# A change to a kernel

A Trainium2 kernel in raw Bass. Each change is traced through the code before it is run; then its result is given, and at the end why.

## The inputs

The reference program's inputs, by name, type and shape:

~~~text
L0_attn_a_x: float32 [8, 512, 128]
L0_attn_a_W_K: float32 [16, 64, 128]
L0_attn_a_W_Q: float32 [16, 64, 128]
L0_attn_a_W_V: float32 [16, 64, 128]
L0_attn_a_W_O: float32 [128, 1024]
L0_attn_b_attn_norm_w: float32 [128]
L0_attn_b_Wq: float32 [128, 1024]
L0_attn_b_Wk: float32 [128, 1024]
L0_attn_b_Wv: float32 [128, 1024]
L0_attn_b_Wo: float32 [1024, 128]
L0_attn_b_attn_out_norm_w: float32 [128]
L0_attn_b_mlp_norm_w: float32 [128]
L0_attn_b_Wgate: float32 [128, 512]
L0_attn_b_Wup: float32 [128, 512]
L0_attn_b_Wdown: float32 [512, 128]
L0_ffn_gamma: float32 [128]
L0_ffn_beta: float32 [128]
L0_ffn_Wr: float32 [128, 8]
L0_ffn_br: float32 [8]
L0_ffn_W1: float32 [8, 128, 512]
L0_ffn_b1: float32 [8, 512]
L0_ffn_W2: float32 [8, 512, 128]
L0_ffn_b2: float32 [8, 128]
~~~

## The kernel

This version passes the check below. Parts that the changes do not touch are left out, as marked.

~~~python
import concourse.bass as bass
from concourse import mybir
from contextlib import ExitStack, contextmanager
f32 = mybir.dt.float32
bf16 = mybir.dt.bfloat16
f32r = mybir.dt.float32r
u32 = mybir.dt.uint32
i32 = mybir.dt.int32
ALU = mybir.AluOpType
ACT = mybir.ActivationFunctionType
AX = mybir.AxisListType
P = 128
B, T, D = 8, 512, 128
NT = T // P
EPS = 1e-5
START = 8
MASKED = -1e10
HUGE = 3e38
HA, DHA = 16, 64
ND = HA * NT
HB, DB = 8, 128
INTER = 512
E, F = 8, 512
FC = F // P
TOP = 2
BLK = 256
BT = BLK // P
MAX_BLOCKS = B * T // BLK
W = D + 2
REGION = B * T + BLK
def build_hybrid(nc, x, W_K, W_Q, W_V, W_O, attn_norm_w, Wq, Wk, Wv, Wo, out_norm_w, mlp_norm_w,
                 Wgate, Wup, Wdown, gamma, beta, Wr, br, W1, b1, W2, b2, out):
    root = ExitStack()
    with root:
        def sb(name, shape, dt=f32, at=root):
            return at.enter_context(nc.sbuf_tensor(name, shape, dt))
        def sem(name, at=root):
            if at is root:
                return at.enter_context(nc.semaphore(name))
# ... lines 40 to 49 left out
        bank = [root.enter_context(nc.psum_tensor(f"bank{k}", [P, 512], f32)) for k in range(8)]
        x_sb = sb("x_sb", [P, (B + 1) * NT, D])
        z_sb = sb("z_sb", [P, (B + 1) * NT, D])
        A_hi, A_lo = sb("A_hi", [P, HB, D], f32r), sb("A_lo", [P, HB, D], f32r)
        WVO_hi, WVO_lo = sb("WVO_hi", [P, HB, DB + D], f32r), sb("WVO_lo", [P, HB, DB + D], f32r)
        Wo_sb = sb("Wo_sb", [P, HB, D])
# ... lines 56 to 59 left out
        W2_sb = sb("W2_sb", [P, E, FC, D])
# ... lines 61 to 65 left out
        gamma_col, beta_col, attn_norm_col, out_norm_col, mlp_norm_col = (
            cols[:, E * FC + k:E * FC + k + 1] for k in range(5))
        moe_const = sb("moe_const", [P, E, D])
# ... lines 69 to 71 left out
        fill = sb("fill", [P, BT, W])
# ... lines 73 to 76 left out
        run_bf = sb("run_bf", [P, E], bf16)
        ones_bf = sb("ones_bf", [P, P], bf16)
        before_bf = sb("before_bf", [P, P], bf16)
        ident = sb("ident", [P, P])
# ... lines 81 to 83 left out
        half = sb("half", [P, NT])
        eps = sb("eps", [P, NT])
        per_dim = sb("per_dim", [P, NT])
        unit = sb("unit", [P, NT])
        ones = sb("ones", [E, P])
# ... lines 89 to 91 left out
        Wq_sb, Wk_sb = z_sb[:, 0:HB, :], z_sb[:, HB:2 * HB, :]
        Wv_sb = z_sb[:, 3 * HB:4 * HB, :].rearrange("p h v -> p (h v)")
        b2_sb = sb("b2_sb", [E, D])
        s_store = sem("s_store")
        s_lin = sem("s_lin")
# ... lines 97 to 104 left out
        class Startup:
            CONSTS = 21
            BANKS = (4, 5, 6, 7, 2, 3, 2, 3)
# ... lines 108 to 178 left out
            def turn(self, pe, job):
# ... lines 180 to 184 left out
                for m in range(4):
                    c = 4 * k + m
                    mm = nc.tensor.transpose(bank[self.BANKS[job]][:, m * P:(m + 1) * P],
# ... lines 188 to 194 left out
            def high(self, act, job):
                w, k = divmod(job, 2)
                dst = (WQT_hi, WKT_hi, WVT_hi, WOT_sb)[w]
# ... lines 198 to 201 left out
            def lower(self, dve, job):
                w, k = divmod(job, 2)
                lo, hi = ((WQT_lo, WQT_hi), (WKT_lo, WKT_hi), (WVT_lo, WVT_hi))[w]
                four = slice(4 * k, 4 * k + 4)
# ... lines 206 to 214 left out
        LN, LN_LN, RMS = range(3)
        class Ahead:
            def __init__(self, name, at, kind, src, scale, bias, want_sum=False, want_htok=False,
                         in_place=False, split=False, whole=True, bankT=bank[0]):
# ... lines 219 to 237 left out
                self.pool_step = sem(name + "_pool_step", at)
                self.rstd = sem(name + "_rstd_ready", at)
# ... lines 240 to 246 left out
                self.of_pool = (self.pool_step, self.rstd, self.sum, self.htok)
            def tiles(self, b, where=None):
                return (self.src if where is None else where)[:, bass.ds(b * NT, NT), :]
            def dve_stats(self, dve, b, u):
                for t in range(NT):
                    nc.vector.bn_stats(self.bn[:, u, t, :],
                                       self.src[:, bass.ds(b * NT + t, 1), :]).then_inc(self.stats, 1)
                dve.wait_ge(self.stats, START + b * NT + NT)
                dve.sem_inc(self.counted, 1)
# ... lines 256 to 311 stand in the diff
                        nc.vector.tensor_scalar(self.xn_sb[:, u, t:t + 1, 0:D], tile, self.power[:, u, 5, t:t + 1], None,
                                                ALU.mult).then_inc(self.xn, 1)
                        continue
                    mean = self.mv[:, u, t, 0:1]
# ... lines 316 to 321 stand in the diff
                                                ALU.mult, ALU.subtract).then_inc(self.y, 1)
            def pool_finish(self, pool, b, u):
                pool.wait_ge(self.xn, START + b * NT + NT)
                if self.want_sum:
                    nc.gpsimd.tensor_tensor(self.sum_sb[:, u, :, :], self.tiles(b, x_sb), self.tiles(b),
                                            ALU.add).then_inc(self.sum, 1)
                if self.want_htok:
                    nc.gpsimd.tensor_tensor(self.htok_sb[:, u, :, :], self.xn_sb[:, u, :, :],
                                            wn_sb[:, :].unsqueeze(1).to_broadcast([P, NT, D]),
                                            ALU.mult).then_inc(self.htok, 1)
            def pe_transpose(self, pe, b, u):
                pe.wait_ge(self.xn, START + b * NT + NT)
                for t in range(NT):
                    mm = nc.tensor.transpose(self.bankT[:, t * P:(t + 1) * P], self.xn_sb[:, u, t, 0:D], ident[:, :])
                mm.then_inc(self.tr, 1)
            def act_evacuate(self, act, b, u, done):
                act.wait_ge(self.tr, START + b + 1)
                for out in ([self.hi] if self.split else []) + ([self.xnT] if self.whole else []):
                    if self.bias is not None:
                        ins = nc.scalar.activation(out[:, u, :], self.bankT[:, :], ACT.Identity, bias=self.bias,
                                                   scale=self.scale)
                    else:
                        ins = nc.scalar.activation(out[:, u, :], self.bankT[:, :], ACT.Copy, scale=self.scale)
# ... lines 345 to 380 left out
        class Route:
# ... lines 382 to 427 left out
            def pe_logits(self, pe, b, u):
                pe.wait_ge(self.xnT_ready, START + b + 1)
                pe.wait_ge(self.slot_ready, START + b)
                for t in range(NT):
                    mm = nc.tensor.matmul(self.bankR[:, t * E:(t + 1) * E], self.norm.xnT[:, u, t * P:(t + 1) * P],
# ... lines 433 to 529 left out
            def pool_scatter_one(self, pool, u, t, k):
                pool.indirect_dma_start(
                    xg, bass.IndirectOffsetOnAxis(ap=self.slot[:, u, t, k:k + 1], axis=0),
                    self.norm.xn_sb[:, u, t, :], None).then_inc(self.scattered[u], 16)
# ... lines 534 to 538 left out
        class Folding:
            def __init__(self, at, free, scratch):
                self.WqT, self.WkT = free[:, 0:HB, :], free[:, HB:2 * HB, :]
                self.WvT = scratch
                self.rb1 = sb("rb1", [P, E, FC, E], at=at)
                self.c = sb("c_sb", [E, D], at=at)
                self.b2_c = sb("b2_c", [E, D], at=at)
                self.const = sb("const_e", [E, D], at=at)
                self.diag = z_sb[0:E, 2 * HB:2 * HB + E, :]
                self.product, self.copied = sem("fold_product", at), sem("fold_copied", at)
                self.rb1_clear, self.rb1_ready = sem("rb1_clear", at), sem("rb1_ready", at)
                self.c_done, self.c_ready, self.csum_done = sem("c_done", at), sem("c_ready", at), sem("csum_done", at)
# ... lines 551 to 629 stand in the diff
                dve.wait_ge(self.rb1_clear, 1)
# ... lines 631 to 674 stand in the diff
                self.over = sb(name + "_x_over", [P, E, MAX_BLOCKS], at=at)
                self.nblocks = sb(name + "_x_nblocks", [P, E], at=at)
                self.fillf = sb(name + "_x_fillf", [P, E], at=at)
                self.counted, self.plan_step = sem(name + "_x_counted", at), sem(name + "_x_plan_step", at)
                self.plan_ready = sem(name + "_x_plan_ready", at)
                self.filled = [sem(f"{name}_x_filled_{of}", at) for of in ("sp", "act")]
# ... lines 681 to 705 left out
            def each_block(self, eng, body, before=None):
# ... lines 707 to 713 left out
                for e in range(E):
                    with eng.Fori(0, n[e]) as i:
                        k, k16 = eng.snap(count), eng.snap(dmas)
                        body(e, i * BLK + e * REGION, k, k16)
                        eng.reg_add(count, count, 1)
                        eng.reg_add(dmas, dmas, 16)
                return eng.snap(count), eng.snap(dmas)
            def pe_count(self, pe, route):
                pe.wait_ge(route.run_ready, START + 2 * B + 2)
                pe.wait_ge(route.slot_ready, START + B)
                nc.tensor.matmul(bank[7][:, 0:E], ones_bf[:, :], run_bf[:, :], start=True,
                                 stop=True).then_inc(self.counted, 1)
            def dve_plan(self, dve):
                dve.wait_ge(self.counted, 1)
                nc.vector.tensor_copy(self.counts[:, :], bank[7][:, 0:E]).then_inc(self.plan_step, 1)
                dve.wait_ge(self.plan_step, 1)
                nc.vector.tensor_tensor(self.fillf[:, :], self.counts[:, :], region_at[:, :],
                                        ALU.add).then_inc(self.plan_step, 1)
                nc.vector.tensor_tensor(self.over[:, :, :],
                                        self.counts[:, :].unsqueeze(2).to_broadcast([P, E, MAX_BLOCKS]),
                                        full_blocks[:, :].unsqueeze(1).to_broadcast([P, E, MAX_BLOCKS]),
                                        ALU.is_gt).then_inc(self.plan_step, 1)
                dve.wait_ge(self.plan_step, 3)
                nc.vector.tensor_copy(fill_at[:, :], self.fillf[:, :]).then_inc(self.plan_ready, 1)
                nc.vector.tensor_reduce(self.nblocks[:, :], self.over[:, :, :], AX.X,
                                        ALU.add).then_inc(self.plan_step, 1)
# ... lines 740 to 745 stand in the diff
                    first = eng.value_load(fill_at[0:1, e:e + 1], min_val=e * REGION, max_val=e * REGION + B * T)
                    eng.dma_start(xg[bass.ds(first, BLK), :].rearrange("(t p) d -> p t d", p=P),
                                  fill[:, :, :]).then_inc(filled, 16)
            def sp_work(self, sp, route):
                begin(sp, self.loaded)
                def load(row, k):
                    sp.wait_ge(self.transposed, k)
                    sp.wait_ge(self.next_token_ready, k)
# ... lines 754 to 761 stand in the diff
                load(0, end)
            def pe_work(self, pe):
                begin(pe, self.transposed, *self.up_done, self.down_done)
                pe.wait_ge(self.plan_ready, 2)
                def transpose(k, k16):
                    pe.wait_ge(self.loaded, k16 + 16)
                    pe.wait_ge(self.xbT_ready, k)
                    for t in range(BT):
                        mm = nc.tensor.transpose(self.bankX[:, t * P:(t + 1) * P], self.xb[:, t, 0:D], ident[:, :])
                    mm.then_inc(self.transposed, 1)
                def expert(e, row, k, k16):
# ... lines 773 to 779 left out
                    for t in range(BT):
                        for c in range(FC):
                            if t == 0:
                                pe.wait_ge(self.hid_ready[c], k + 1)
                            mm = nc.tensor.matmul(self.bankY[:, t * D:(t + 1) * D], self.hid[:, c, t * P:(t + 1) * P],
# ... lines 785 to 845 left out
        with stage() as st:
            PAIRS, HALVES = HA // 2, HA
# ... lines 848 to 862 left out
            folding = Folding(st, free, prob[:, 1, :, :].rearrange("p a s -> p (a s)")[:, 0:HB * D]
                              .rearrange("p (h e) -> p h e", e=D))
            experts = Experts("f1", st, hid=prob[:, 0, :, :].rearrange("p a s -> p (a s)")[:, 0:FC * BLK]
# ... lines 866 to 883 left out
            X_ADD, ROUTE_STATS, ROUTE_RSTD, ROUTE_NORM, ROUTE_TR, ROUTE_LOGITS, ROUTE_RANK = 3, 4, 5, 7, 9, 11, 15
# ... lines 885 to 896 left out
            with nc.Block() as block:
                @block.tensor
                def _(pe):
# ... lines 900 to 914 left out
                    def scores(b, n):
                        g = n // 2
                        for which in ("big", "small"):
# ... lines 918 to 923 left out
                            for left, right in ((K_hi, Q_hi), (K_hi, Q_lo), (K_lo, Q_hi)):
                                for a in range(2):
                                    r = slice(DHA * a, DHA * a + DHA)
                                    mm = nc.tensor.matmul(bankS[which][a][:, 0:width[i]], left[r, g % 2, tile],
# ... lines 928 to 931 left out
                    def PV(b, m):
# ... lines 933 to 938 left out
                        for which in ("big", "small"):
                            for a in range(2):
                                heads = slice(DHA * a, DHA * a + DHA)
                                mm = nc.tensor.matmul(bankZ[heads, 0:width[tiles_of(m)[which]]],
# ... lines 943 to 948 left out
                    def out_of(b, g):
# ... lines 950 to 952 left out
                        for i in range(NT):
                            mm = nc.tensor.matmul(bankO[:, i * D:(i + 1) * D], zT[:, g % 2, i * P:(i + 1) * P],
# ... lines 955 to 1005 left out
                    pe.wait_ge(startup.const, startup.CONSTS)
# ... lines 1007 to 1020 left out
                    pe.wait_ge(v_ready, START + 1)
# ... lines 1022 to 1024 left out
                    each_row(pe, row)
                    PV(B - 1, HALVES - 2)
# ... lines 1027 to 1040 stand in the diff
                    begin(act, xnT_ready, q_hi_ready, k_hi_ready, v_ready, prob_ready, zT_ready, *route.of_act)
                    startup.act_small(act)
                    act.wait_ge(startup.const, startup.CONSTS)
                    nc.scalar.activation(warm[:, :], half[:, :], ACT.Exp)
                    for job in range(4):
                        startup.high(act, job)
# ... lines 1047 to 1049 left out
                    def evac_Q(b, g):
                        act.wait_ge(q_done, START + b * PAIRS + g + 1)
                        nc.scalar.activation(Q_hi[:, g % 2, :], bankQ[:, :], ACT.Copy).then_inc(q_hi_ready, 1)
                    def evac_K(b, g):
                        act.wait_ge(k_done, START + b * PAIRS + g + 1)
                        nc.scalar.activation(K_hi[:, g % 2, :], bankK[:, :], ACT.Copy).then_inc(k_hi_ready, 1)
                    def evac_V(b, quarter, part):
                        act.wait_ge(v_done, START + b * PAIRS + 2 * quarter + part + 1)
                        if quarter >= 2 or not is_row(b, 0):
                            act.wait_ge(Vs_ready, START + b * HALVES + 4 * (quarter - 1))
                        nc.scalar.activation(V_sb[:, quarter % 2, 2 * part:2 * part + 2, :],
                                             bankK[:, :].rearrange("p (t d) -> p t d", t=2),
                                             ACT.Copy).then_inc(v_ready, 1)
# ... lines 1063 to 1065 left out
                    def row(b, u):
                        first, last = is_row(b, 0), is_row(b, B - 1)
                        for n in range(HALVES):
# ... lines 1069 to 1096 left out
                            elif n == 1 and not first:
                                evac_z(b - 1, PAIRS - 1)
# ... lines 1099 to 1101 left out
                    evac_V(0, 0, 1)
                    startup.high(act, 6)
# ... lines 1104 to 1113 stand in the diff
                    begin(dve, masked, q_ready, k_ready, rinv_ready, x_done, *ahead.of_dve, *route.of_dve)
                    route.dve_begin(dve)
# ... lines 1116 to 1125 left out
                    def low_Q(b, g):
                        dve.wait_ge(q_hi_ready, START + b * PAIRS + g + 1)
                        nc.vector.tensor_tensor(Q_lo[:, g % 2, :], bankQ[:, :], Q_hi[:, g % 2, :],
                                                ALU.subtract).then_inc(q_ready, 1)
                    def low_K(b, g):
                        dve.wait_ge(k_hi_ready, START + b * PAIRS + g + 1)
# ... lines 1132 to 1190 left out
                    low_K(0, 0)
                    each_row(dve, row)
# ... lines 1193 to 1204 stand in the diff
                def _(pool):
                    begin(pool, Vs_ready, *ahead.of_pool, *route.of_pool)
                    startup.pool(pool)
                    ahead.pool_rstd(pool, 0, 0)
                    prime(pool, *route.scattered)
                    def scale_V(b, m):
                        quarter, small, big = m // 4, tiles_of(m)["small"], tiles_of(m)["big"]
                        pair = slice(2 * DHA * (m // 2 % 2), 2 * DHA * (m // 2 % 2) + 2 * DHA)
                        pool.wait_ge(v_ready, START + b * PAIRS + 2 * quarter + 2)
                        pool.wait_ge(rinv_ready, START + b * HALVES + m + 1)
                        nc.gpsimd.tensor_tensor(
# ... lines 1216 to 1218 left out
                            ALU.mult).then_inc(Vs_ready, 1)
                    def row(b, u):
                        first, last = is_row(b, 0), is_row(b, B - 1)
                        scatter_too = not first and not is_row(b, 1)
                        for n in range(HALVES):
                            if n >= 1:
                                scale_V(b, n - 1)
                            elif not first:
                                scale_V(b - 1, HALVES - 1)
# ... lines 1228 to 1236 stand in the diff
                                    route.pool_may_scatter(pool, b - 2)
# ... lines 1238 to 1251 stand in the diff
            def __init__(self, name, at, ring):
                self.ring = ring
# ... lines 1254 to 1307 left out
        def linear_attention_stage():
            with stage() as st:
# ... lines 1310 to 1322 left out
                bankJ, bankA, bankY, bankO = bank[0], bank[1], bank[2:4], bank[4:8]
# ... lines 1324 to 1330 left out
                dim_eps_ready = sem("b_dim_eps_ready", st)
# ... lines 1332 to 1338 stand in the diff
                def head_of_job(s):
                    return (s + 4) % HB
                with nc.Block() as block:
                    @block.tensor
                    def _(pe):
                        begin(pe, G_done, C_done, att_done, y_done, o_done, ahead.tr)
                        def project_G(q, u, h):
                            matmul3(bankJ[:, :], A_hi[:, h, :], A_lo[:, h, :], ahead.hi[:, u, :],
                                    ahead.lo[:, u, :]).then_inc(G_done, 1)
                        def gram(u):
                            for j in range(NT - 1):
                                mm = nc.tensor.matmul(
# ... lines 1351 to 1354 left out
                            mm.then_inc(C_done, 1)
# ... lines 1356 to 1364 left out
                        def values(b, u, s):
                            g, i = group_chunk(s)
                            ps = bankY[s % 2]
                            four = ps[:, :].rearrange("p (h i) -> p h i", i=P)
# ... lines 1369 to 1377 left out
                        def outputs(b, s):
                            g, i = group_chunk(s)
                            pe.wait_ge(y_ready, START + b * NS + s + 1)
                            for pair in range(2):
                                pe.wait_ge(added, START + (b * NS + s - 2) * 4 + 2 * pair + 2)
                                for m in (2 * pair, 2 * pair + 1):
                                    h, cols_of_m = 4 * g + m, slice(m % 2 * (DB + D), (m % 2 + 1) * (DB + D))
                                    mm = matmul3(bankO[s % 2 * 2 + pair][:, cols_of_m],
# ... lines 1386 to 1429 left out
                    def _(act):
# ... lines 1431 to 1444 left out
                        def square(b, s):
                            for m in range(4):
                                if m % 2 == 0:
                                    act.wait_ge(o_done, START + (b * NS + s) * 2 + m // 2 + 1)
                                ins = nc.scalar.activation(
# ... lines 1450 to 1487 left out
                    def _(pool):
# ... lines 1489 to 1494 left out
                        def root(b, s):
                            n = b * NS + s
                            pool.wait_ge(squares, START + n + 1)
                            nc.gpsimd.tensor_tensor(ms[:, s % 2, :], ss[:, s % 2, :], dim_eps[:, :],
                                                    ALU.add).then_inc(pool_root, 1)
                            pool.wait_ge(pool_root, START + n + 1)
                            nc.gpsimd.tensor_tensor(ro[:, s % 2, :], ms[:, s % 2, :], half[:, :],
                                                    ALU.pow).then_inc(root_ready, 1)
                        def row(b, u):
                            first, last = is_row(b, 0), is_row(b, B - 1)
                            for s in range(NS):
# ... lines 1506 to 1509 left out
                                if s == HTOK_AT and not last:
                                    if not first:
# ... lines 1512 to 1521 stand in the diff
                    @block.vector
# ... lines 1523 to 1608 left out
        def mlp_stage():
            with stage() as st:
# ... lines 1611 to 1617 left out
                experts = Experts("f2", st)
# ... lines 1619 to 1630 left out
                with nc.Block() as block:
                    @block.tensor
                    def _(pe):
                        begin(pe, gate_done, up_done, row_done, ahead.tr, *route.of_pe)
                        ahead.pe_transpose(pe, 0, 0)
                        def row(b, u):
# ... lines 1637 to 1652 left out
                            for t in range(NT):
                                for c in range(C):
                                    mm = nc.tensor.matmul(bankD[u][:, t * D:(t + 1) * D],
# ... lines 1656 to 1670 left out
                    def _(act):
# ... lines 1672 to 1674 left out
                        def row(b, u):
# ... lines 1676 to 1681 left out
                            if not is_row(b, 0):
                                route.norm.act_evacuate(act, b - 1, 1 - u, route.xnT_ready)
                                route.act_exp(act, b - 1, 1 - u)
                            nc.scalar.activation(warm[:, :], half[:, :], ACT.Silu)
                            ahead.act_evacuate(act, b + 1, 1 - u, xnT_ready)
# ... lines 1687 to 1693 stand in the diff
                        begin(dve, act_ready, x_done, *ahead.of_dve, *route.of_dve)
# ... lines 1695 to 1697 left out
                        def route_stats(b, u):
                            dve.wait_ge(x_done, START + b + 1)
                            dve.sem_inc(x_complete, 1)
                            route.norm.dve_stats(dve, b, u)
# ... lines 1702 to 1708 left out
                        def row(b, u):
# ... lines 1710 to 1732 left out
                            nc.vector.tensor_tensor(x_sb[:, bass.ds(b * NT, NT), :], ahead.sum_sb[:, u, :, :],
                                                    bankD[u][:, :].rearrange("p (t e) -> p t e", e=D),
                                                    ALU.add).then_inc(x_done, 1)
# ... lines 1736 to 1741 left out
                        route.dve_rmax(dve, B - 1, 1)
                        route.dve_shift(dve, B - 1, 1)
                        route_select(B - 1, 1)
                        route_place(B - 1, 1)
                        experts.dve_plan(dve)
                        experts.dve_work(dve)
                    @block.gpsimd
                    def _(pool):
                        begin(pool, *ahead.of_pool, *route.of_pool)
                        ahead.pool_rstd(pool, 0, 0)
                        ahead.pool_finish(pool, 0, 0)
                        prime(pool, *route.scattered)
                        def row(b, u):
                            early = is_row(b, 0) or is_row(b, 1)
                            if not is_row(b, 0):
                                route.norm.pool_rstd(pool, b - 1, 1 - u)
                            ahead.pool_rstd(pool, b + 1, 1 - u)
# ... lines 1759 to 1762 left out
                        route.norm.pool_rstd(pool, B - 1, 1)
                        route.pool_scatter(pool, B - 2, 0)
                        route.pool_scatter(pool, B - 1, 1)
# ... lines 1766 to 1772 stand in the diff
        combine_stage()
# ... lines 1774 to 1793 left out
~~~

## The check

Each version is built for the chip and then run in the instruction-level simulator with its race detector on. The run must end, and the outputs must be finite and agree with the reference within bounds. A version can fail by a data race, a semaphore race, a deadlock, NaN or inf, wrong values, a read of memory that it has not written, or a refusal by the build. The simulator fills memory that was never written with NaN and refuses most reads of bytes that still belong to an earlier tile. The race detector takes semaphore waits and drains, with what follows from them, as order. Queue order serves between TensorE's matmuls and transposes, except in the row-tile case below; on another engine it does not order a compute instruction's write after an earlier compute instruction's read, whatever the distance. It also counts as data races, when nothing orders them, two engines on one PSUM bank and 32-partition quadrant, reads included; two matmuls from different row tiles of one tiling mode into one bank and quadrant; and two Pool instructions in which different Q7 cores both read or both write the same 16 partitions, the cores being counted from each operand's start partition. A wait on an engine's compute instruction covers its earlier compute instructions. Most reads of SBUF or PSUM bytes last written under another tensor's name are refused, padding included.

## Change 1, to the kernel above

~~~diff
--- before.py
+++ after.py
@@ -256,56 +256,43 @@
                 for t in range(NT):
                     nc.vector.bn_aggr(self.mv[:, u, t, :], self.bn[:, u, t, :]).then_inc(self.moments, 1)
             def pool_rstd(self, pool, b, u):
-                self.pool_rstd_first(pool, b, u)
-                if self.kind == LN_LN:
-                    self.pool_rstd_second(pool, b, u)
-            def pool_chain(self, pool, b, done):
-                per_row = {LN: 1, LN_LN: 7 if self.in_place else 5, RMS: 3}[self.kind]
-                done = [done]
-                def then_next(ins):
-                    done[0] += 1
-                    ins.then_inc(self.pool_step, 1)
-                    pool.wait_ge(self.pool_step, START + b * per_row + done[0])
-                return then_next, done
-            def pool_rstd_first(self, pool, b, u):
                 pw = [self.power[:, u, k, :] for k in range(8)]
                 mean, var = self.mv[:, u, :, 0], self.mv[:, u, :, 1]
-                TT = nc.gpsimd.tensor_tensor
-                then_next, done = self.pool_chain(pool, b, 0)
+                TT, TS = nc.gpsimd.tensor_tensor, nc.gpsimd.tensor_scalar
                 pool.wait_ge(self.moments, START + b * NT + NT)
                 if self.kind == RMS:
-                    then_next(TT(pw[1], mean, mean, ALU.mult))
-                    then_next(TT(pw[2], pw[1], var, ALU.add))
-                    then_next(TT(pw[3], pw[2], eps[:, :], ALU.add))
+                    TT(pw[1], mean, mean, ALU.mult).then_inc(self.pool_step, 1)
+                    pool.wait_ge(self.pool_step, START + 3 * b + 1)
+                    TT(pw[2], pw[1], var, ALU.add).then_inc(self.pool_step, 1)
+                    pool.wait_ge(self.pool_step, START + 3 * b + 2)
+                    TT(pw[3], pw[2], eps[:, :], ALU.add).then_inc(self.pool_step, 1)
+                    pool.wait_ge(self.pool_step, START + 3 * b + 3)
                     TT(pw[5], pw[3], half[:, :], ALU.pow).then_inc(self.rstd, 1)
                     return
-                then_next(TT(pw[1], var, eps[:, :], ALU.add))
                 if self.kind == LN:
+                    TT(pw[1], var, eps[:, :], ALU.add).then_inc(self.pool_step, 1)
+                    pool.wait_ge(self.pool_step, START + b + 1)
                     TT(pw[5], pw[1], half[:, :], ALU.pow).then_inc(self.rstd, 1)
                     return
-                then_next(TT(pw[0], pw[1], half[:, :], ALU.pow))
-            def pool_rstd_second(self, pool, b, u):
-                pw = [self.power[:, u, k, :] for k in range(8)]
-                mean, var = self.mv[:, u, :, 0], self.mv[:, u, :, 1]
-                TT = nc.gpsimd.tensor_tensor
-                then_next, done = self.pool_chain(pool, b, 2)
+                TT(pw[2], var, eps[:, :], ALU.add).then_inc(self.pool_step, 1)
+                TS(pw[3], var, 1.0 + EPS, EPS * EPS, ALU.mult, ALU.add).then_inc(self.pool_step, 1)
+                pool.wait_ge(self.pool_step, START + 2 * b + 2)
+                TT(self.power[:, u, 4:6, :], self.power[:, u, 2:4, :],
+                   half[:, :].unsqueeze(1).to_broadcast([P, 2, NT]), ALU.pow).then_inc(self.rstd, 1)
                 if self.in_place:
-                    TT(pw[6], pw[0], unit[:, :], ALU.add).then_inc(self.pool_step, 1)
-                    TT(pw[7], pw[0], mean, ALU.mult).then_inc(self.pool_step, 1)
-                    done[0] += 2
-                then_next(TT(pw[2], pw[0], pw[0], ALU.mult))
-                then_next(TT(pw[3], pw[2], var, ALU.mult))
-                then_next(TT(pw[4], pw[3], eps[:, :], ALU.add))
-                TT(pw[2], pw[4], half[:, :], ALU.pow).then_inc(self.rstd, 1)
-                pool.wait_ge(self.rstd, START + 2 * b + 1)
-                TT(pw[5], pw[0], pw[2], ALU.mult).then_inc(self.rstd, 1)
+                    pool.wait_ge(self.rstd, START + 3 * b + 1)
+                    TT(pw[6], pw[4], unit[:, :], ALU.add).then_inc(self.rstd, 1)
+                    TT(pw[7], pw[4], mean, ALU.mult).then_inc(self.rstd, 1)
+            def wait_rstd(self, eng, b, update=False):
+                per_row = 3 if self.in_place else 1
+                eng.wait_ge(self.rstd, START + per_row * b + (3 if update else 1))
             def dve_y_to(self, dve, b, u, where):
                 for t in range(NT):
                     nc.vector.tensor_scalar(where[:, bass.ds(b * NT + t, 1), :], self.src[:, bass.ds(b * NT + t, 1), :],
-                                            self.mv[:, u, t, 0:1], self.power[:, u, 0, t:t + 1],
+                                            self.mv[:, u, t, 0:1], self.power[:, u, 4, t:t + 1],
                                             ALU.subtract, ALU.mult).then_inc(self.y, 1)
             def dve_normalise(self, dve, b, u):
-                dve.wait_ge(self.rstd, START + ((2 * b + 2) if self.kind == LN_LN else (b + 1)))
+                self.wait_rstd(dve, b)
                 for t in range(NT):
                     tile = self.src[:, bass.ds(b * NT + t, 1), :]
                     if self.kind == RMS:
@@ -316,6 +303,7 @@
                     nc.vector.tensor_scalar(self.xn_sb[:, u, t:t + 1, 0:D], tile, mean, self.power[:, u, 5, t:t + 1],
                                             ALU.subtract, ALU.mult).then_inc(self.xn, 1)
                 if self.in_place:
+                    self.wait_rstd(dve, b, update=True)
                     for t in range(NT):
                         tile = self.src[:, bass.ds(b * NT + t, 1), :]
                         nc.vector.tensor_scalar(tile, tile, self.power[:, u, 6, t:t + 1], self.power[:, u, 7, t:t + 1],
@@ -551,79 +539,82 @@
                 self.b2_c_ready, self.const_ready = sem("b2_c_ready", at), sem("const_ready", at)
                 self.diag_ready = sem("diag_ready", at)
                 self.moe_done, self.moe_copied = sem("moe_const_done", at), sem("moe_const_copied", at)
+                self.bankC, self.bankT, self.bankA = bank[1], bank[4:8], bank[4:6]
+                self.bankV, self.bankVO, self.bankM = bank[6:8], bank[2:4], bank[6:8]
                 self.scaled = sem("Wo_scaled", at)
                 self.Wv_hi_ready, self.low = sem("Wv_hi_ready", at), sem("fold_low", at)
                 self.vo_product, self.vo_copied = sem("fold_vo_product", at), sem("fold_vo_copied", at)
                 self.VO_hi_ready = sem("fold_VO_hi_ready", at)
-            def pe(self, pe, experts):
+            def pe_first(self, pe):
                 pe.wait_ge(s_lin, 48)
-                job = 1
-                for src in (Wq_sb, Wk_sb):
-                    for k in range(2):
-                        for m in range(4):
-                            mm = nc.tensor.transpose(bank[job][:, m * P:(m + 1) * P], src[:, 4 * k + m, :], ident[:, :])
-                        mm.then_inc(self.product, 1)
-                        job += 1
+                for job, src in enumerate((Wq_sb, Wq_sb, Wk_sb, Wk_sb)):
+                    for m in range(4):
+                        mm = nc.tensor.transpose(self.bankT[job][:, m * P:(m + 1) * P],
+                                                 src[:, 4 * (job % 2) + m, :], ident[:, :])
+                    mm.then_inc(self.product, 1)
                 pe.wait_ge(self.rb1_ready, E)
                 pe.wait_ge(s_big, 96)
-                pe.wait_ge(experts.plan_step, 1)
                 for e in range(E):
                     for c in range(FC):
-                        mm = nc.tensor.matmul(bank[7][0:E, 0:D], self.rb1[:, e, c, :], W2_sb[:, e, c, :],
+                        mm = nc.tensor.matmul(self.bankC[0:E, 0:D], self.rb1[:, e, c, :], W2_sb[:, e, c, :],
                                               start=(e == 0 and c == 0), stop=(e == E - 1 and c == FC - 1))
                 mm.then_inc(self.c_done, 1)
+            def pe_second(self, pe):
                 pe.wait_ge(self.copied, 4)
                 for k in range(2):
                     for m in range(4):
                         h = 4 * k + m
-                        mm = nc.tensor.matmul(bank[job][:, m * D:(m + 1) * D], self.WqT[:, h, :], self.WkT[:, h, :],
-                                              start=True, stop=True)
+                        mm = nc.tensor.matmul(self.bankA[k][:, m * D:(m + 1) * D], self.WqT[:, h, :],
+                                              self.WkT[:, h, :], start=True, stop=True)
                     mm.then_inc(self.product, 1)
-                    job += 1
                 for k in range(2):
                     for m in range(4):
                         h = 4 * k + m
-                        mm = nc.tensor.transpose(bank[1 + k][:, m * P:(m + 1) * P], Wv_sb[:, h * DB:(h + 1) * DB],
-                                                 ident[:, :])
+                        mm = nc.tensor.transpose(self.bankV[k][:, m * P:(m + 1) * P],
+                                                 Wv_sb[:, h * DB:(h + 1) * DB], ident[:, :])
                     mm.then_inc(self.vo_product, 1)
+            def pe_third(self, pe):
                 pe.wait_ge(self.scaled, 1)
                 for k in range(2):
                     pe.wait_ge(self.vo_copied, k + 1)
                     for m in range(4):
                         h = 4 * k + m
-                        mm = nc.tensor.matmul(bank[3 + k][:, m * D:(m + 1) * D], self.WvT[:, h, :], Wo_sb[:, h, :],
+                        mm = nc.tensor.matmul(self.bankVO[k][:, m * D:(m + 1) * D], self.WvT[:, h, :], Wo_sb[:, h, :],
                                               start=True, stop=True)
                     mm.then_inc(self.vo_product, 1)
                 pe.wait_ge(self.c_ready, 1)
                 pe.wait_ge(self.b2_c_ready, 1)
-                nc.tensor.matmul(bank[7][0:E, 0:D], ones[:, 0:E], self.c[:, :], start=True,
+                nc.tensor.matmul(self.bankC[0:E, 0:D], ones[:, 0:E], self.c[:, :], start=True,
                                  stop=True).then_inc(self.csum_done, 1)
                 pe.wait_ge(self.diag_ready, 1)
-                pe.wait_ge(self.copied, 6)
+                for g in range(2):
+                    nc.tensor.matmul(self.bankM[g][:, :], ones[:, :], self.diag[:, 4 * g:4 * g + 4, :],
+                                     start=True, stop=True).then_inc(self.moe_done, 1)
                 pe.wait_ge(self.low, 4)
-                for g in range(2):
-                    nc.tensor.matmul(bank[5 + g][:, :], ones[:, :], self.diag[:, 4 * g:4 * g + 4, :],
-                                     start=True, stop=True).then_inc(self.moe_done, 1)
                 pe.wait_ge(self.moe_copied, 2)
-            def act(self, act):
-                job = 0
-                for dst in (self.WqT, self.WkT, A_hi):
-                    for k in range(2):
-                        act.wait_ge(self.product, job + 1)
-                        nc.scalar.activation(dst[:, 4 * k:4 * k + 4, :],
-                                             bank[1 + job][:, :].rearrange("p (h e) -> p h e", e=D),
-                                             ACT.Copy).then_inc(self.copied, 1)
-                        job += 1
+            def act_first(self, act):
+                for job, dst in enumerate((self.WqT, self.WqT, self.WkT, self.WkT)):
+                    k = job % 2
+                    act.wait_ge(self.product, job + 1)
+                    nc.scalar.activation(dst[:, 4 * k:4 * k + 4, :],
+                                         self.bankT[job][:, :].rearrange("p (h e) -> p h e", e=D),
+                                         ACT.Copy).then_inc(self.copied, 1)
                 nc.scalar.activation(WVO_hi[:, :, 0:DB], Wv_sb.rearrange("p (h v) -> p h v", v=DB),
                                      ACT.Copy).then_inc(self.Wv_hi_ready, 1)
+            def act_second(self, act):
+                for k in range(2):
+                    act.wait_ge(self.product, k + 5)
+                    nc.scalar.activation(A_hi[:, 4 * k:4 * k + 4, :],
+                                         self.bankA[k][:, :].rearrange("p (h e) -> p h e", e=D),
+                                         ACT.Copy).then_inc(self.copied, 1)
                 for k in range(2):
                     act.wait_ge(self.vo_product, k + 1)
                     nc.scalar.activation(self.WvT[:, 4 * k:4 * k + 4, :],
-                                         bank[1 + k][:, :].rearrange("p (h e) -> p h e", e=D),
+                                         self.bankV[k][:, :].rearrange("p (h e) -> p h e", e=D),
                                          ACT.Copy).then_inc(self.vo_copied, 1)
                 for k in range(2):
                     act.wait_ge(self.vo_product, k + 3)
-                    nc.scalar.activation(WVO_hi[:, 4 * k:4 * k + 4, DB:], bank[3 + k][:, :].rearrange(
+                    nc.scalar.activation(WVO_hi[:, 4 * k:4 * k + 4, DB:], self.bankVO[k][:, :].rearrange(
                         "p (h e) -> p h e", e=D), ACT.Copy, scale=DB ** 0.5).then_inc(self.VO_hi_ready, 1)
             def dve_early(self, dve):
                 nc.vector.memset(self.rb1[:, :, :, :], 0.0).then_inc(self.rb1_clear, 1)
@@ -631,44 +622,47 @@
                 for e in range(E):
                     nc.vector.tensor_scalar(self.rb1[:, e, :, e], b1_col[:, e * FC:(e + 1) * FC], 0.0, None,
                                             ALU.max).then_inc(self.rb1_ready, 1)
-            def dve(self, dve):
+            def dve_scale(self, dve):
+                dve.wait_ge(s_lin, 48)
+                nc.vector.tensor_scalar(Wo_sb[:, :, :], Wo_sb[:, :, :], out_norm_col, None,
+                                        ALU.mult).then_inc(self.scaled, 1)
+            def dve_c(self, dve):
                 dve.wait_ge(self.c_done, 1)
-                nc.vector.tensor_tensor(self.c[:, :], bank[7][0:E, 0:D], b2_sb[:, :],
+                nc.vector.tensor_tensor(self.c[:, :], self.bankC[0:E, 0:D], b2_sb[:, :],
                                         ALU.add).then_inc(self.c_ready, 1)
                 dve.wait_ge(self.c_ready, 1)
                 nc.vector.tensor_tensor(self.b2_c[:, :], b2_sb[:, :], self.c[:, :],
                                         ALU.subtract).then_inc(self.b2_c_ready, 1)
-                dve.wait_ge(s_lin, 48)
-                nc.vector.tensor_scalar(Wo_sb[:, :, :], Wo_sb[:, :, :], out_norm_col, None,
-                                        ALU.mult).then_inc(self.scaled, 1)
+            def dve_last(self, dve):
                 for k in range(2):
                     four = slice(4 * k, 4 * k + 4)
                     dve.wait_ge(self.copied, 5 + k)
-                    nc.vector.tensor_tensor(A_lo[:, four, :], bank[5 + k][:, :].rearrange("p (h e) -> p h e", e=D),
+                    nc.vector.tensor_tensor(A_lo[:, four, :],
+                                            self.bankA[k][:, :].rearrange("p (h e) -> p h e", e=D),
                                             A_hi[:, four, :], ALU.subtract).then_inc(self.low, 1)
                 for k in range(2):
                     four = slice(4 * k, 4 * k + 4)
                     dve.wait_ge(self.VO_hi_ready, k + 1)
                     nc.vector.scalar_tensor_tensor(
-                        out=WVO_lo[:, four, DB:], in0=bank[3 + k][:, :].rearrange("p (h e) -> p h e", e=D),
+                        out=WVO_lo[:, four, DB:], in0=self.bankVO[k][:, :].rearrange("p (h e) -> p h e", e=D),
                         scalar=DB ** 0.5, in1=WVO_hi[:, four, DB:], op0=ALU.mult,
                         op1=ALU.subtract).then_inc(self.low, 1)
                 dve.wait_ge(self.csum_done, 1)
                 dve.wait_ge(self.b2_c_ready, 1)
-                nc.vector.tensor_tensor(self.const[:, :], bank[7][0:E, 0:D], self.b2_c[:, :],
+                nc.vector.tensor_tensor(self.const[:, :], self.bankC[0:E, 0:D], self.b2_c[:, :],
                                         ALU.add).then_inc(self.const_ready, 1)
                 dve.wait_ge(self.const_ready, 1)
                 nc.vector.tensor_tensor(self.diag[:, :, :], self.const[:, :].unsqueeze(1).to_broadcast([E, E, D]),
                                         ident[0:E, 0:E].unsqueeze(2).to_broadcast([E, E, D]),
                                         ALU.mult).then_inc(self.diag_ready, 1)
+                for g in range(2):
+                    dve.wait_ge(self.moe_done, g + 1)
+                    nc.vector.tensor_copy(moe_const[:, 4 * g:4 * g + 4, :],
+                                          self.bankM[g][:, :].rearrange("p (e d) -> p e d", d=D)
+                                          ).then_inc(self.moe_copied, 1)
                 dve.wait_ge(self.Wv_hi_ready, 1)
                 nc.vector.tensor_tensor(WVO_lo[:, :, 0:DB], Wv_sb.rearrange("p (h v) -> p h v", v=DB),
                                         WVO_hi[:, :, 0:DB], ALU.subtract).then_inc(self.low, 1)
-                for g in range(2):
-                    dve.wait_ge(self.moe_done, g + 1)
-                    nc.vector.tensor_copy(moe_const[:, 4 * g:4 * g + 4, :],
-                                          bank[5 + g][:, :].rearrange("p (e d) -> p e d", d=D)
-                                          ).then_inc(self.moe_copied, 1)
         class Experts:
             def __init__(self, name, at, hid=None):
                 self.counts = sb(name + "_x_counts", [P, E], at=at)
@@ -740,6 +734,7 @@
                 dve.wait_ge(self.plan_step, 4)
                 nc.vector.tensor_scalar(blocks[:, :], self.nblocks[:, :], 1.0, None,
                                         ALU.max).then_inc(self.plan_ready, 1)
+            BY_SP = 6
             def fill(self, eng, some, filled):
                 eng.wait_ge(self.plan_ready, 2)
                 for e in some:
@@ -754,8 +749,8 @@
                     sp.dma_start(self.xb[:, :, :], xg[bass.ds(row, BLK), :].rearrange("(t p) d -> p t d", p=P)
                                  ).then_inc(self.loaded, 16)
                 def rows_written():
-                    for filled in self.filled:
-                        sp.wait_ge(filled, 16 * (E // 2))
+                    sp.wait_ge(self.filled[0], 16 * self.BY_SP)
+                    sp.wait_ge(self.filled[1], 16 * (E - self.BY_SP))
                     for u in range(2):
                         sp.wait_ge(route.scattered[u], PRIMED + B // 2 * 16 * TOP * NT)
                 end, _ = self.each_block(sp, lambda e, row, k, k16: load(row, k), rows_written)
@@ -1027,14 +1022,16 @@
                     out_of(B - 1, PAIRS - 2)
                     PV(B - 1, HALVES - 1)
                     out_of(B - 1, PAIRS - 1)
+                    pe.wait_ge(v_ready, START + B * PAIRS)
+                    folding.pe_first(pe)
                     route.norm.pe_transpose(pe, B - 1, 1)
                     route.pe_logits(pe, B - 1, 1)
+                    folding.pe_second(pe)
                     route.pe_rank(pe, B - 1, 1)
-                    experts.pe_count(pe, route)
-                    pe.wait_ge(v_ready, START + B * PAIRS)
                     pe.wait_ge(zT_ready, START + B * PAIRS)
                     pe.wait_ge(x_done, START + B)
-                    folding.pe(pe, experts)
+                    experts.pe_count(pe, route)
+                    folding.pe_third(pe)
                     experts.pe_work(pe)
                 @block.scalar
                 def _(act):
@@ -1104,10 +1101,11 @@
                     startup.high(act, 7)
                     each_row(act, row)
                     evac_z(B - 1, PAIRS - 1)
+                    folding.act_first(act)
                     route.norm.act_evacuate(act, B - 1, 1, route.xnT_ready)
                     route.act_exp(act, B - 1, 1)
-                    folding.act(act)
-                    experts.fill(act, range(E // 2, E), experts.filled[1])
+                    folding.act_second(act)
+                    experts.fill(act, range(experts.BY_SP, E), experts.filled[1])
                     experts.act_work(act)
                 @block.vector
                 def _(dve):
@@ -1193,12 +1191,14 @@
                     invert(B - 1, HALVES - 1)
                     x_add(B - 1)
                     route_stats(B - 1, 1)
+                    folding.dve_scale(dve)
                     route.dve_normalise(dve, B - 1, 1)
+                    folding.dve_c(dve)
                     for n in ROUTE_DVE:
                         for part in ROUTE_DVE[n]:
                             part(dve, B - 1, 1)
                     experts.dve_plan(dve)
-                    folding.dve(dve)
+                    folding.dve_last(dve)
                     dve.wait_ge(folding.moe_copied, 2)
                     experts.dve_work(dve)
                 @block.gpsimd
@@ -1228,9 +1228,7 @@
                             if n == AHEAD_RSTD and not last:
                                 ahead.pool_rstd(pool, b + 1, 1 - u)
                             if not first and n == ROUTE_RSTD:
-                                route.norm.pool_rstd_first(pool, b - 1, 1 - u)
-                            if not first and n == ROUTE_RSTD + 1:
-                                route.norm.pool_rstd_second(pool, b - 1, 1 - u)
+                                route.norm.pool_rstd(pool, b - 1, 1 - u)
                             if scatter_too and n in SCATTER_AT:
                                 t, k = divmod(SCATTER_AT.index(n), TOP)
                                 if n == SCATTER_AT[0]:
@@ -1238,14 +1236,14 @@
                                 route.pool_scatter_one(pool, u, t, k)
                     each_row(pool, row)
                     scale_V(B - 1, HALVES - 1)
+                    route.norm.pool_rstd(pool, B - 1, 1)
                     route.pool_scatter(pool, B - 2, 0)
-                    route.norm.pool_rstd(pool, B - 1, 1)
                     route.pool_scatter(pool, B - 1, 1)
                     experts.pool_work(pool)
                 @block.sync
                 def _(sp):
                     startup.sp(sp)
-                    experts.fill(sp, range(E // 2), experts.filled[0])
+                    experts.fill(sp, range(experts.BY_SP), experts.filled[0])
                     experts.sp_work(sp, route)
         head_weights.close()
         class Combine:
@@ -1332,7 +1330,7 @@
                 pool_root, root_ready = sem("b_pool_root", st), sem("b_root_ready", st)
                 added = sem("b_heads_added", st)
                 TR_AT, NORM_AT, HTOK_AT, Y_AT, C_AT = 2, 0, 1, 3, 7
-                COMBINE_AT, STATS_AT, RSTD_AT = (4, 5), 6, (6, 7)
+                COMBINE_AT, STATS_AT, RSTD_AT = (4, 5), 6, 6
                 combine = Combine("b", st, 2)
                 def group_chunk(s):
                     return divmod(s % NS, NT)
@@ -1512,10 +1510,8 @@
                                         pool.wait_ge(y_done, START + b * NS)
                                     ahead.pool_finish(pool, b + 1, 1 - u)
                                 if not last and not is_row(b, B - 2):
-                                    if s == RSTD_AT[0]:
-                                        ahead.pool_rstd_first(pool, b + 2, u)
-                                    if s == RSTD_AT[1]:
-                                        ahead.pool_rstd_second(pool, b + 2, u)
+                                    if s == RSTD_AT:
+                                        ahead.pool_rstd(pool, b + 2, u)
                         each_row(pool, row)
                         for s in range(NS - 3, NS):
                             root(B - 1, s)
@@ -1687,7 +1683,7 @@
                         each_row_of_m(act, row)
                         route.norm.act_evacuate(act, B - 1, 1, route.xnT_ready)
                         route.act_exp(act, B - 1, 1)
-                        experts.fill(act, range(E // 2, E), experts.filled[1])
+                        experts.fill(act, range(experts.BY_SP, E), experts.filled[1])
                         experts.act_work(act)
                     @block.vector
                     def _(dve):
@@ -1766,7 +1762,7 @@
                         experts.pool_work(pool)
                     @block.sync
                     def _(sp):
-                        experts.fill(sp, range(E // 2), experts.filled[0])
+                        experts.fill(sp, range(experts.BY_SP), experts.filled[0])
                         experts.sp_work(sp, route)
         linear_attention_stage()
         mlp_stage()
~~~

### Trace

1. Hunks in order.
 - `Ahead.pool_rstd`: the chain is replaced. LN_LN uses `pw[2..7]`. `pool_step` rises 2 per row, `rstd` 1 or 3. New `wait_rstd`; `dve_y_to` reads slot 4.
 - `dve_normalise`: waits through `wait_rstd`, with another before the in-place update.
 - `Folding`: named banks C=1, T=4..7, A=4,5, V=6,7, VO=2,3, M=6,7. `pe` is split in three, `act` in two, `dve` into scale, c and last.
 - `Experts`: `BY_SP = 6`, with new counts on `filled[0]` and `filled[1]`.
 - Attention stage, PE: `pe_first` before the last route transpose, `pe_second` after the logits, then rank, three waits, `pe_count`, `pe_third`.
 - Attention stage, ACT: `act_first` before the last evacuation, `act_second` after `act_exp`.
 - Attention stage, DVE: `dve_scale`, `dve_c` and `dve_last` are placed around the route.
 - Pool: one `pool_rstd` per row; the last one moves ahead of a scatter.
 - Linear stage: `RSTD_AT = 6`. MLP stage: fills split 6 and 2.

2. LN_LN algebra. The first rstd is r = (v+e)^-1/2. The second normalisation sees variance v/(v+e), so the product is ((v+e)(v/(v+e)+e))^-1/2 = (v + e·v + e²)^-1/2. The line `TS(pw[3], var, 1.0 + EPS, EPS * EPS, ALU.mult, ALU.add)` gives v(1+e)+e². The pow over slots 2:4 writes 4:6, so slot 4 is r and slot 5 the product. In place, tile·(r+1) − r·mean matches `pw[6]` and `pw[7]` if `unit` is one, as in the earlier formula. The values hold.

3. Counts for `pool_step` and `rstd`. Row 0: two increments, wait START+2. Row 3: wait START+8 = START+6+2. Row 7: START+16. In place, `rstd` at row 0 is 1 after the pow, and Pool waits for it before issuing slots 6 and 7, so the first wait can be met only by the pow; DVE's update waits for 3. Row 7 gives 22 and 24. Without in-place it is b+1. RMS keeps 3 steps and LN keeps 1. All agree.

4. Does Pool overwrite slots 2 and 3 of a half while its older pow still reads them? Pool first waits for `moments` of the new row. DVE issues those after normalising the older row in that half, and that normalise waited for `rstd`. The visible order closes this. The callers of `dve_y_to` are left out, so their wait is not decided here. The Pool operands are SBUF tiles, legal for that engine.

5. Fill counts. SP fills experts 0..5: 6·16 = 96, against `16 * self.BY_SP` = 96. ACT fills 6 and 7: 32, against 16·2. Each queue has its own semaphore, and the regions stay disjoint because `REGION = B * T + BLK`. Closed for both stages.

6. `pe_first` and `act_first`. PE transposes into banks 4, 5, 6, 7, raising `product` to 1..4. ACT waits `job + 1`, copies to `WqT` and `WkT`, and raises `copied` to 4. PE then writes bank 1 for c and raises `c_done`. The attention, route and `free` assignments are in omitted lines, so their overlap with banks 1 and 4..7 is not decided.

7. `pe_second`. `pe.wait_ge(self.copied, 4)` shows ACT has finished with banks 4..7. The A products go to banks 4 and 5 (`product` 5, 6). The Wv transposes go to `self.bankV[k]`: k=0 is bank 6 and k=1 is bank 7, raising `vo_product` to 1 and 2. ACT in `act_second` waits `product` 5 and 6, writes A_hi, then waits `vo_product` 1 and 2, reads bank 6 and then bank 7, and raises `vo_copied` to 1 and 2. These pairs are ordered.

8. Next PE use of bank 7. After `pe_second` come `pe_rank`, waits on `zT_ready` and `x_done`, and `experts.pe_count(pe, route)`. That issues `nc.tensor.matmul(bank[7][:, 0:E], ones_bf..., start=True...)`. Is ACT's read of bank 7, the one that raises `vo_copied` to 2, ordered before it?
 - The `vo_copied` waits are in `pe_third`: `pe.wait_ge(self.vo_copied, k + 1)`, which is after `pe_count`.
 - `zT_ready` at START+B·PAIRS comes from `evac_z(B - 1, PAIRS - 1)`, issued on ACT before `act_first`.
 - `x_done` comes from DVE's `x_add(B - 1)`, before `dve_scale`, `dve_c` and `dve_last` there.
 - `run_ready` and `slot_ready` come from the route. The route's last ACT work in the printed queue is `route.act_exp(act, B - 1, 1)`, which precedes `folding.act_second(act)`. A wait on it covers only earlier ACT instructions.

9. Could an indirect chain order it? DVE between `route_stats` and `dve_plan` runs `dve_scale` (waits `s_lin`), normalise, `dve_c` (waits `c_done` and its own results) and the route parts. Its first `copied` wait is in `dve_last`, after `dve_plan`. Pool's tail is `pool_rstd`, the scatters and expert work, with no folding semaphore. The route bodies are partly omitted, but Route is shared with the MLP stage and `vo_copied` belongs to Folding; the printed ACT queue raises nothing for the route after `act_exp`. No chain from the bank 7 copy to `pe_count` exists.

10. Consequence. The count matmul covers all 128 partitions, columns 0..7, of bank 7. ACT reads all 512 columns there as the transposed Wv of heads 4..7. The bytes overlap, and the same bank and all quadrants are touched by TensorE and ScalarE. The Trainium skill's PSUM page says such a pair collides without arbitration and must be guarded by bank and quadrant. Then `dve_plan` reads `bank[7][:, 0:E]` after `counted`, also unordered with ACT's read. If ACT were late, head 4's first 8 columns would hold counts. The old order avoided this: `pe_count` ran before the folding, and bank 7 was reused only after `plan_step` 1.

11. Does PE queue order help? It orders the Wv transpose before the count matmul, write against write. It says nothing of ACT's read.

12. Remaining places. VO goes to banks 2 and 3 after the `x_done` wait. The csum write to bank 1 follows `c_ready`. M in banks 6 and 7 follows the `vo_copied` waits, and `diag_ready` comes after DVE's count copy. `low` reaches 4 through A and VO, the fifth being the Wv part after the moe copies, so `pe.wait_ge(self.low, 4)` is satisfiable. `scaled`, `c_ready`, `diag_ready` and `moe_copied` are each raised without needing a later PE step. No cycle shows. Apart from its own `pool_step` and `rstd`, Pool's moved `pool_rstd(B-1)` waits only for moments that DVE issues after `x_add`, which needs neither of the scatters behind it.

13. Weighing. The arithmetic, the counts and the liveness hold on the printed lines. The missing order between ACT's evacuation of `bankV[1]` and the count matmul in the same bank exists on every schedule, since it is a missing edge rather than a timing accident. The detector should meet it in the attention stage's tail, before any output comparison. The forecast is a data race on PSUM bank 7.

Verdict before the run: it fails with a data race (chance of passing: 4 in 100).

### Result

The version failed with a data race.

~~~text
PsumBankConflict: PSUM bank conflict (core 0): PE WRITE(bank7) and the earlier Activation READ(bank7) both use PSUM bank 7, partitions 0-31, and nothing orders them: the earlier instruction is Activation instruction #820 and engine PE is only synchronized with Activation instructions through #816.
Prior Instruction I-5792 : ACT Activation wait:S[fold_vo_product]>=2 out=[dt.float32@prob_set+1792:[[5120, 128], [1, 512]]] in=[dt.float32@bank7_set:[[512, 128], [1, 512]], 0, 1, 0] func=ActivationFunctionType.Copy  update:S[fold_vo_copied]++1
Current Instruction I-3700 :  PE Matmult wait:S[f1_slot_ready]>=16 out=[dt.float32@bank7_set:[[512, 128], [1, 8]]] in=[dt.bfloat16@run_bf_set:[[8, 128], [1, 8]], dt.bfloat16@ones_bf_set:[[128, 128], [1, 128]]] start_tensor_calc=True stop_tensor_calc=True tile_size=(128, 128) tile_position=(0, 0)  update:S[f1_x_counted]++1
~~~

## Trying a fix

Steps 8 to 11 found it: I-3700 is `pe_count`'s matmul into bank 7, and I-5792 is ACT's copy raising `fold_vo_copied` to 2. PE is synchronized through Activation #816, short of #820. The repair waits for both copies before `pe_count`, keeping the new order.

~~~diff
--- before.py
+++ after.py
@@ -1031,4 +1031,5 @@
                     pe.wait_ge(zT_ready, START + B * PAIRS)
                     pe.wait_ge(x_done, START + B)
+                    pe.wait_ge(folding.vo_copied, 2)
                     experts.pe_count(pe, route)
                     folding.pe_third(pe)
~~~

The wait orders both ACT copies before the count matmul, and `counted` carries that order to DVE's read of bank 7. For these two copies `act_second` waits only for `product` 5, 6 and `vo_product` 1, 2, all raised by `pe_second`, and ACT's waits before it need nothing from `pe_count` on, so no cycle arises. The count of 2 is exact. The main risk is a second fault in `pe_third` or the linear stage, where left-out callers of `dve_y_to` may wait on the changed `rstd` counts. Chance of passing: 85 in 100.

The patched version passed the check.

The pass confirms that the missing order was the reported fault and that no second one shows in the simulator; the patched version was not run on a chip. The patch cures it, and 2 is the exact count. It gives up the overlap of the count matmul with ACT's two `WvT` copies and makes `pe_third`'s waits on `vo_copied` redundant. The forecast's worry about `dve_y_to` was a guess at left-out callers; the pass showed no fault there.

## Why change 1 failed

The deciding rule is that two engines on one PSUM bank and quadrant need an order. It comes from the check and from the Trainium skill's PSUM page, which gives a collision error and wrong read data if they overlap. Before the change, the wait on `plan_step` held folding's use of the bank until DVE had copied the counts out. The result on hardware can be wrong if the two overlap; this was not run there.

The trace in hindsight. The forecast was right. Steps 8 and 9 decided it: they listed the waits ahead of the count matmul and found no chain to it from the last `WvT` copy. A detail of step 1 is false and changes nothing: it puts three waits between rank and `pe_count`, but the diff leaves two there, `zT_ready` and `x_done`, as step 8 says; the `v_ready` wait moved ahead of `pe_first`. Recounted: `rstd` in place at row 7 is 22 and then 24, fills are 96 and 32, and `low` totals 5 with the wait at 4. Step 10's head 4, columns 0..7, is right for k=1, m=0. Step 9 relied partly on left-out Route bodies; the message settles that doubt. Step 4 calls its order visible, but the row bodies that place DVE's normalise of the older row before its moments of the new one are partly left out; the patched version's pass showed no race there. The patched version's pass supports the counts and liveness of steps 3, 5 and 12 in the simulator. The bank overlaps left open in step 6 also raised nothing there.

To carry over. When work on a PSUM bank is moved ahead of another user of the same bank and quadrant, check that a wait, direct or through other engines, orders the later access after the evacuating engine's read. A wait that stands after that access does not.
